# A change to a kernel

A Trainium2 kernel in raw Bass. Each change is traced through the code before it is run; then its result is given, and at the end why.

## The inputs

From the reference program:

~~~python
kernel_name = 'mk_prb_d2_jaxref_r8_30dc58'
~~~

The reference program's inputs, by name, type and shape:

~~~text
L0_attn_x: float32 [8, 512, 128]
L0_attn_W_f: float32 [128, 128]
L0_attn_b_f: float32 [128]
L0_attn_W_i: float32 [128, 128]
L0_attn_b_i: float32 [128]
L0_attn_W_h: float32 [128, 128]
L0_attn_b_h: float32 [128]
L0_ffn_kernel: bfloat16 [128, 128]
L0_ffn_input_scale: float32 [1]
L0_ffn_kernel_scale: float32 [1]
L0_ffn_bias: bfloat16 [128]
L1_attn_in_proj_w: float32 [1032, 128]
L1_attn_conv_w: float32 [768, 1, 4]
L1_attn_conv_b: float32 [768]
L1_attn_dt_bias: float32 [4]
L1_attn_A_log: float32 [4]
L1_attn_D: float32 [4]
L1_attn_fc_D_w: float32 [4, 256]
L1_attn_norm_w: float32 [256]
L1_attn_out_proj_w: float32 [128, 256]
L1_ffn_gate_w: float32 [128, 8]
L1_ffn_w1: float32 [8, 128, 256]
L1_ffn_w2: float32 [8, 256, 128]
L1_ffn_w3: float32 [8, 128, 256]
~~~

## The kernel

This version passes the check below. Parts that the changes do not touch are left out, as marked.

~~~python
from contextlib import ExitStack
import numpy as np
import concourse.bass as bass
from concourse import mybir
P = 128
B, S, D = 8, 512, 128
NT = S // P
TILES = B * NT
# ... lines 9 to 14 stand in the diff
SLOT_TILES = (B * S * TOP + E * (P - 1)) // P + 1
EPS = 1e-5
CLAMP = 40.0
FP8_MIN = 2.0 ** -6
FP8_MAGIC = 1.5 * 2.0 ** 20
# ... lines 20 to 26 stand in the diff
IDENT, AFTER, BEFORE, UPTO, FROM, ONES = range(6)
def shape_constants():
    k = np.arange(P)[:, None]
    j = np.arange(P)[None, :]
    return np.stack([k == j, k > j, k < j, k <= j, k >= j, k + j >= 0], 1).astype(np.float32)
ROUTE_GAP, ROUTE_BOTH, ROUTE_ALL = 14, 15, 43
EX_LAST = (SLOT_TILES - 1) // DEEP * DEEP
def unit(u):
# ... lines 35 to 41 stand in the diff
        def sem(name):
            return ctx.enter_context(nc.semaphore(name))
        bank = [ctx.enter_context(nc.psum_tensor(f"bank{i}", [P, 512], F32)) for i in range(8)]
        conv_ps = bank[0:2]
# ... lines 46 to 48 left out
        state_ps = bank[5]
        tm_ps = [bank[5], bank[2], bank[3], bank[4]]
        l0a_ps, l0b_ps = bank[6], bank[7]
        x_all = sb("x_all", [P, TILES, D])
        logits = sb("logits", [P, TILES, E])
        cst = sb("cst", [P, 6, P])
        ident, ones = cst[:, IDENT, :], cst[:, ONES, :]
        wg = sb("wg", [P, 3, P])
        bg = sb("bg", [P, 3])
        kq = sb("kq", [P, P], BF16)
        kraw = sb("kraw", [P, P], BF16)
        b8 = sb("b8", [P, 1], BF16)
# ... lines 61 to 68 stand in the diff
        dcol = sb("dcol", [P, CT])
        wfd = sb("wfd", [P, CT, INNER])
        nw = sb("nw", [P, CT])
        wout = sb("wout", [P, CT, D])
# ... lines 73 to 88 left out
        val = sb("val", [P, S])
        hT = sb("hT", [P, S])
        xq16 = sb("xq16", [P, S], BF16)
        xqs = sb("xqs", [P, S])
        magic = sb("magic", [P, S])
        xqr = sb("xqr", [P, S])
        xq = sb("xq", [P, S], BF16)
# ... lines 96 to 101 stand in the diff
        xtm = sb("xtm", [P, NT, INNER])
        btm = sb("btm", [P, 2, NT, P])
        dtr = sb("dtr", [P, NT, 2 * HEADS])
        dtc = sb("dtc", [P, NT, 2 * HEADS])
        dt = sb("dt", [P, NT, 2 * HEADS])
        adt = sb("adt", [P, NT, 2 * HEADS])
        ea = sb("ea", [P, 4, NT, HEADS])
        xdt = sb("xdt", [P, 2, NT, INNER])
        gm = sb("gm", [P, 2, NT, P])
        seg = sb("seg", [P, 2, HEADS, P])
        dec = sb("dec", [P, 2, HEADS, P])
        mm_ = sb("mm_", [P, 2, HEADS, P])
        xdd = sb("xdd", [P, 2, INNER])
        state = sb("state", [P, 2, INNER])
        stt_ = sb("stt_", [P, INNER])
        yo = sb("yo", [P, INNER])
        yt = sb("yt", [P, 2, INNER])
# ... lines 119 to 130 stand in the diff
        def reuse(n):
            taken[0] += n
# ... lines 133 to 148 left out
        slot = sb("slot", [P, TOP, TILES], U32)
        tile_ef = sb("tile_ef", [P, SLOT_TILES])
        tile_e = sb("tile_e", [P, SLOT_TILES], I32)
        ids = sb("ids", [P, TOP, TILES, 1], I32)
        spare = sb("spare", [P, PAY])
# ... lines 154 to 166 stand in the diff
        lh_r, cd_r, ed_r, ld_r, spd_r, li_r, gt_r = (sem(n) for n in ("lh_r", "cd_r", "ed_r", "ld_r", "spd_r", "li_r", "gt_r"))
        g_r, v_r, h_r = sem("g_r"), sem("v_r"), sem("h_r")
        q_v, q_p, ffn_mm, y_r, yb_r, hs_r = (sem(n) for n in ("q_v", "q_p", "ffn_mm", "y_r", "yb_r", "hs_r"))
        trh, x1_r, xn2_r, tr2, uT_r, lg_mm, lg_r = (sem(n) for n in ("trh", "x1_r", "xn2_r", "tr2", "uT_r", "lg_mm", "lg_r"))
        dt_mm, dt_v, dt_s, ea_mm, ea_r = (sem(n) for n in ("dt_mm", "dt_v", "dt_s", "ea_mm", "ea_r"))
        cv_mm, cv_r, tm_mm, tm_r, g_mm, gm_r, fd_mm, sk_r, nb_r, xdt_r = (
            sem(n) for n in ("cv_mm", "cv_r", "tm_mm", "tm_r", "g_mm", "gm_r", "fd_mm", "sk_r", "nb_r", "xdt_r"))
        seg_r, seg_mm, dec_r, m_r, xdd_r, yd_mm, st_mm, stp_r, st_r, yo_r, yt_r, sh_mm = (
            sem(n) for n in ("seg_r", "seg_mm", "dec_r", "m_r", "xdd_r", "yd_mm", "st_mm", "stp_r", "st_r", "yo_r", "yt_r", "sh_mm"))
        nbs_r, ya_r, yg_r, sq_r, ms_mm, ms_r, rms_r, pj_mm, acc_r = (
            sem(n) for n in ("nbs_r", "ya_r", "yg_r", "sq_r", "ms_mm", "ms_r", "rms_r", "pj_mm", "acc_r"))
        ld_w, ld_t, slots_zero, rows_st, ids_in = (
            sem(n) for n in ("ld_w", "ld_t", "slots_zero", "rows_st", "ids_in"))
        ld_stage, scattered, pair_in = ([sem(f"{n}{q}") for q in range(2)] for n in ("ld_stage", "scattered", "pair_in"))
        xe_in, y_out = ([sem(f"{n}{q}") for q in range(DEEP)] for n in ("xe_in", "y_out"))
        route, gap_exp, rank_mm = sem("route"), sem("gap_exp"), sem("rank_mm")
        xeT_mm, xeT_r, row_r, h_mm, sg_r, hid_r, hidT_mm, hidT_r, y_mm, ye_r = (
            sem(n) for n in ("xeT_mm", "xeT_r", "row_r", "h_mm", "sg_r", "hid_r", "hidT_mm", "hidT_r", "y_mm",
                             "ye_r"))
        carried = sem("carried")
        sum1, sum2, spare_r = sem("sum1"), sem("sum2"), sem("spare_r")
        per_batch = {1: [dt_mm, pj_mm, ea_mm, ea_r, ms_mm, ms_r, rms_r],
                     2: [dt_s, g_mm, gm_r, fd_mm, sk_r, nb_r, xdt_r, nbs_r, ya_r, yg_r, sq_r],
                     4: [tm_mm, tm_r, stp_r, acc_r],
                     5: [dt_v],
                     6: [xdd_r, st_mm, st_r, yo_r],
                     8: [cv_mm, cv_r, seg_r, seg_mm, dec_r, m_r, yd_mm, yt_r, sh_mm]}
# ... lines 194 to 217 stand in the diff
            sp.dma_start(spare[:, D:D + 1].bitcast(I32), spare_ids).then_inc(ld_t, 16)
            sp.dma_start(ids[:, :, :, 0], row_ids).then_inc(ld_t, 16)
            sp.dma_start(iota[:], iotas).then_inc(ld_t, 16)
            sp.wait_ge(ld_t, 48)
            sp.dma_start(slots_d.rearrange("(t p) w -> p t w", p=P),
                         spare[:].unsqueeze(1).to_broadcast([P, SLOT_TILES, PAY])).then_inc(slots_zero, 16)
            with sp.Fori(0, B) as b:
                sp.wait_ge(xn2_r, 4 * b + 4)
                sp.dma_start(rows_d[bass.ds(b * NT, NT), :, :].rearrange("t p d -> p t d"), xn[:]).then_inc(rows_st, 16)
            sp.wait_ge(rows_st, 16 * B)
            for b in range(B):
                if b >= 2:
                    sp.wait_ge(scattered[b % 2], 16 * NT * TOP * (b // 2))
# ... lines 231 to 246 left out
            for one in y_out:
                sp.wait_ge(one, 16 * SLOT_TILES // DEEP)
            by_token = pairs_d[0:B * S * TOP].rearrange("(g t p k) d -> g p t k d", p=P, k=TOP, t=NT)
            for b in range(B):
                if b >= 2:
                    sp.wait_ge(sum2, NT * (b - 1))
                sp.dma_start(pair[:, b % 2], by_token[b]).then_inc(pair_in[b % 2], 16)
                if b >= 1:
                    store(b - 1)
            store(B - 1)
            sp.wait_ge(out_st, 16 * B)
        @block.tensor
        def _(pe):
            def l0_transpose(b):
                pe.wait_ge(xn_r, 4 * b + 4)
                if not (isinstance(b, int) and b == 0):
                    pe.wait_ge(uT_r, b)
                for j in range(NT):
                    mm = nc.tensor.transpose(l0a_ps[:, j * P:(j + 1) * P], xn[:, j, :], ident)
                mm.then_inc(tr1, 1)
            def l0_gates(b, g):
                pe.wait_ge(xnT_r, b + 1)
                ps = (l0b_ps, l0a_ps, l0b_ps)[g]
                if g == 0 and not (isinstance(b, int) and b == 0):
# ... lines 271 to 273 left out
                nc.tensor.matmul(ps[:], wg[:, g, :], xnT[:], start=True, stop=True).then_inc(pre_mm, 1)
            def l0_ffn(b):
                pe.wait_ge(pre_r, 3 * b + 2)
                pe.wait_ge(q_p, 2 * b + 2)
                nc.tensor.matmul(l0a_ps[:], kq[:], xq[:], start=True, stop=True).then_inc(ffn_mm, 1)
            def l0_back(b):
                pe.wait_ge(pre_r, 3 * b + 3)
                pe.wait_ge(hs_r, b + 1)
                for j in range(NT):
                    mm = nc.tensor.transpose(l0b_ps[:, j * P:(j + 1) * P], hT[:, j * P:(j + 1) * P], ident)
                mm.then_inc(trh, 1)
            def l0_u(b):
                pe.wait_ge(y_r, b + 1)
                pe.wait_ge(xn2_r, 4 * b + 4)
                for j in range(NT):
# ... lines 289 to 294 stand in the diff
                    mm = nc.tensor.matmul(l0b_ps[:, j * E:(j + 1) * E], uT[:, 3 + j * P:3 + (j + 1) * P], gate[:],
                                          start=True, stop=True)
                mm.then_inc(lg_mm, 1)
            def mx_dt(b):
                pe.wait_ge(uT_r, b)
# ... lines 300 to 306 stand in the diff
                    pe.wait_ge(cv_r, 8 * b + n - 1)
# ... lines 308 to 320 stand in the diff
                pe.wait_ge(*((ms_r, b), (acc_r, 4 * b), (sk_r, 2 * b + 1), (sk_r, 2 * b + 2))[n])
                for q in range(4):
                    if n < 2:
                        c = 2 * n + q // 2
                        src = xs[:, q % 2, 1 + c * P:1 + (c + 1) * P]
                    else:
                        src = bc[:, 2 * (n - 2), q * P:(q + 1) * P]
                    mm = nc.tensor.transpose(tm_ps[n][:, q * P:(q + 1) * P], src, ident)
                mm.then_inc(tm_mm, 1)
            def mx_gram(b, d):
                pe.wait_ge(cv_r, 8 * b + 6)
                pe.wait_ge(tm_r, 4 * b + 3 + d)
                ps = (bank[3], bank[4])[d]
                for c in range(NT):
                    mm = nc.tensor.matmul(ps[:, c * P:(c + 1) * P], bc[:, 2 * d, c * P:(c + 1) * P],
# ... lines 336 to 344 left out
            def mx_skip(b, ct):
# ... lines 346 to 348 left out
                for k in range(CT):
                    mm = nc.tensor.matmul((bank[3], bank[4])[ct][:], wfd[:, k, ct * P:(ct + 1) * P], xs[:, k, 1:S + 1],
# ... lines 351 to 364 left out
            def mx_output(b, u):
# ... lines 366 to 376 left out
                for h in range(HEADS):
                    mm = nc.tensor.matmul(y_ps[:, INNER + h * HDIM:INNER + (h + 1) * HDIM], mm_[:, u % 2, h, :],
# ... lines 379 to 388 left out
            def mx_shift(b, u):
                d, c, _ = unit(u)
                pe.wait_ge(yt_r, 8 * b + u + 1)
                lo = c * P + (1 if d == 0 else -1)
                first, last = max(lo, 0), min(lo + P, S)
                for ct in range(CT):
                    mm = nc.tensor.matmul(conv_ps[ct][:, first:last], yt[:, u % 2, ct * P:(ct + 1) * P],
                                          cst[:, IDENT, first - lo:last - lo], start=False, stop=(u == STEPS - 1),
                                          skip_group_check=True)
                mm.then_inc(sh_mm, 1)
            def mx_project(b):
                pe.wait_ge(sq_r, 2 * b + 2)
# ... lines 401 to 407 stand in the diff
                for j in range(NT):
                    for ct in range(CT):
                        mm = nc.tensor.matmul(seg_ps[:, j * P:(j + 1) * P], yg[:, ct, j * P:(j + 1) * P], wout[:, ct, :],
                                              start=(ct == 0), stop=(ct == CT - 1))
                mm.then_inc(pj_mm, 1)
            def mixer(b, nxt):
                def l0(f, *a):
                    if nxt is not None:
                        f(nxt, *a)
# ... lines 417 to 462 left out
            def layer0(b):
                l0_transpose(b)
                for g in range(3):
                    l0_gates(b, g)
                l0_ffn(b)
                l0_back(b)
                l0_u(b)
                l0_logits(b)
# ... lines 471 to 490 left out
            def ex_hiddenT(i, n, first):
# ... lines 492 to 494 left out
                for f in range(CT):
                    mm = nc.tensor.transpose(bank[4 + n % 2][:, f * P:(f + 1) * P], hid[:, n % 2, f * P:(f + 1) * P], ident)
                mm.then_inc(hidT_mm, 1)
            def ex_out(i, n, first):
# ... lines 499 to 502 left out
                for f in range(CT):
                    mm = nc.tensor.matmul(bank[6 + n % 2][:, 0:D], hidT[:, n % 2, f * P:(f + 1) * P],
# ... lines 505 to 517 left out
            def experts():
                pe.wait_ge(acc_r, NT * (B + 1))
                pe.wait_ge(yg_r, 2 * (B + 1))
                pe.wait_ge(ms_r, B + 1)
# ... lines 522 to 526 left out
                with pe.Fori(1, EX_LAST // DEEP) as group:
                    for n in range(DEEP):
                        ex_step(group * DEEP + n, n)
# ... lines 530 to 543 stand in the diff
            mixer(B, None)
            experts()
        @block.vector
        def _(v):
            def norm_stats(b, half):
                if half == 1:
                    v.wait_ge(x1_r, b + 1)
                    v.memset(carrier[:], 0.0)
                for j in range(NT):
                    v.bn_stats(st[:, j, :], x_all[:, bass.ds(b * NT + j, 1), :]).then_inc(bst, 1)
                if half == 1 or not (isinstance(b, int) and b == 0):
                    v.wait_ge(rs, 2 * b + half)
                v.wait_ge(bst, 8 * b + 4 * half + 4)
                v.memset(carrier[:], 0.0)
                for j in range(NT):
                    v.bn_aggr(mv[:, j, :], st[:, j, :]).then_inc(bag, 1)
            def norm_apply(b, half):
                v.wait_ge(rs, 2 * b + half + 1)
                if half == 1:
                    v.wait_ge(tr1, b + 1)
                elif not (isinstance(b, int) and b == 0):
                    v.wait_ge(tr2, b)
                    v.wait_ge(rows_st, 16 * b)
                for j in range(NT):
                    v.tensor_scalar(xn[:, j, :], x_all[:, bass.ds(b * NT + j, 1), :].rearrange("p a d -> p (a d)"),
                                    mv[:, j, 0:1], rstd[:, j:j + 1],
                                    ALU.subtract, ALU.mult).then_inc((xn_r, xn2_r)[half], 1)
            def l0_clamps(b):
                v.wait_ge(pre_r, 3 * b + 2)
                v.tensor_scalar(cl[:, 0:2, :], pre[:, 0:2, :], CLAMP, None, ALU.min).then_inc(cl_r, 1)
                v.wait_ge(pre_r, 3 * b + 3)
                v.tensor_scalar(cl[:, 2, :], pre[:, 2, :], 0.0, None, ALU.min).then_inc(cl_r, 1)
            def l0_quantise(b):
                v.wait_ge(xnT_r, b + 1)
                if not (isinstance(b, int) and b == 0):
                    v.wait_ge(q_p, 2 * b)
                v.tensor_copy(xq16[:], xnT[:]).then_inc(q_v, 1)
                v.wait_ge(q_v, 4 * b + 1)
                v.tensor_scalar(xqs[:], xq16[:], iscale[:, 0:1], None, ALU.mult).then_inc(q_v, 1)
                v.wait_ge(q_v, 4 * b + 2)
                v.tensor_scalar(magic[:].bitcast(U32), xqs[:].bitcast(U32), 0x7F800000, None,
                                ALU.bitwise_and).then_inc(q_v, 1)
                v.wait_ge(q_v, 4 * b + 3)
                v.tensor_scalar(magic[:], magic[:], FP8_MIN, FP8_MAGIC, ALU.max, ALU.mult).then_inc(q_v, 1)
            def l0_softplus(b):
                v.wait_ge(ln_r, b + 1)
                v.tensor_tensor(ex[:, 0:2, :], pre[:, 0:2, :], ex[:, 0:2, :], ALU.max).then_inc(sp_r, 1)
                v.wait_ge(sp_r, b + 1)
                v.tensor_tensor(diff[:], ex[:, 0, :], ex[:, 1, :], ALU.subtract).then_inc(df_r, 1)
                v.wait_ge(df_r, b + 1)
                v.tensor_scalar(cld[:], diff[:], CLAMP, None, ALU.min).then_inc(cd_r, 1)
            def l0_gatelogs(b):
                v.wait_ge(ld_r, b + 1)
                v.tensor_tensor(lgt[:, 0, :], diff[:], cld[:], ALU.max).then_inc(spd_r, 1)
                v.wait_ge(spd_r, b + 1)
                v.tensor_tensor(lgt[:, 1, :], lgt[:, 0, :], diff[:], ALU.subtract).then_inc(li_r, 1)
            def l0_recur(b):
                v.wait_ge(gt_r, b + 1)
                v.scalar_tensor_tensor(val[:], pre[:, 2, :], 0.0, lgt[:, 2, :], ALU.max, ALU.add).then_inc(g_r, 1)
                v.wait_ge(g_r, b + 1)
                v.tensor_tensor(val[:], val[:], lgt[:, 1, :], ALU.mult).then_inc(v_r, 1)
                v.wait_ge(v_r, b + 1)
                v.tensor_tensor_scan(hT[:], lgt[:, 0, :], val[:], 1.0, ALU.mult, ALU.add).then_inc(h_r, 1)
                v.wait_ge(y_r, b + 1)
                v.tensor_scalar(y16b[:], y16[:], b8[:, 0:1], None, ALU.add).then_inc(yb_r, 1)
            def l0_residual(b):
# ... lines 610 to 615 stand in the diff
                              l0b_ps[:, 0:NT * E].rearrange("p (t e) -> p t e", t=NT)).then_inc(lg_r, 1)
            def mx_dt(b):
                v.wait_ge(dt_mm, b + 1)
                v.tensor_tensor(dtr[:], gram_ps[:, 0:NT * 8].rearrange("p (t e) -> p t e", t=NT),
                                dtb[:].unsqueeze(1).to_broadcast([P, NT, 8]), ALU.add).then_inc(dt_v, 1)
# ... lines 621 to 625 left out
                v.tensor_tensor(adt[:], dt[:], a_neg[:].unsqueeze(1).to_broadcast([P, NT, 8]), ALU.mult).then_inc(dt_v, 1)
# ... lines 627 to 670 left out
            def mx_state(b, u):
# ... lines 672 to 678 left out
                v.tensor_tensor(stt_[:].rearrange("p (h q) -> p h q", h=HEADS),
                                state[:, d, :].rearrange("p (h q) -> p h q", h=HEADS),
                                ea[:, 2 + d, c, :].unsqueeze(2).to_broadcast([P, HEADS, HDIM]), ALU.mult).then_inc(stp_r, 1)
                v.wait_ge(stp_r, 4 * b + u - 1)
                v.tensor_tensor(state[:, d, :], stt_[:], half, ALU.add).then_inc(st_r, 1)
            def mx_neighbours(b, ct):
                v.wait_ge(nb_r, 2 * b + ct + 1)
                v.wait_ge(sk_r, 2 * b + ct + 1)
                v.scalar_tensor_tensor(skip[:, ct, :], nb[:, ct, :], dcol[:, ct:ct + 1], skip[:, ct, :],
                                       ALU.mult, ALU.add).then_inc(nbs_r, 1)
            def mx_gate(b):
# ... lines 690 to 699 stand in the diff
                v.wait_ge(rms_r, b + 1)
                v.wait_ge(pj_mm, b + 1)
                for j in range(NT):
                    row = x_all[:, bass.ds((b - 1) * NT + j, 1), :].rearrange("p a d -> p (a d)")
                    v.scalar_tensor_tensor(row, seg_ps[:, j * P:(j + 1) * P], rms[:, j:j + 1], row,
                                           ALU.mult, ALU.add).then_inc(acc_r, 1)
            def mixer(b, nxt):
                def l0(f, *a):
                    if nxt is not None:
                        f(nxt, *a)
# ... lines 710 to 721 left out
                for u in range(STEPS):
# ... lines 723 to 729 left out
                    if u == 0:
                        l0(l0_softplus)
                    if u == 1:
                        l0(l0_gatelogs)
                    if u == 2:
                        l0(l0_recur)
                    if u == 4:
                        l0(l0_residual)
# ... lines 738 to 760 stand in the diff
                    steps[0] += 1
                    assert at is None or steps[0] == at, steps
                    ins.then_inc(route, 1)
                    v.wait_ge(route, steps[0])
                def over_e(x):
                    return x.unsqueeze(2).to_broadcast([P, TILES, E])
# ... lines 767 to 769 left out
                v.wait_ge(lg_r, B)
                then(v.tensor_scalar(rev[:], iota[:, 0:E], -1.0, float(E), ALU.mult, ALU.add))
                for k in range(TOP):
                    src = logits[:] if k == 0 else pos
# ... lines 774 to 843 left out
            def combine():
                for b in range(B):
                    v.wait_ge(pair_in[b % 2], 16 * (b // 2 + 1))
                    for k, done in enumerate((sum1, sum2)):
                        if k == 1:
                            v.wait_ge(sum1, NT * (b + 1))
                        for j in range(NT):
# ... lines 851 to 882 stand in the diff
            routing()
            mixer(B, None)
# ... lines 885 to 887 left out
        def _(s):
            act = nc.scalar.activation
            def l0_xnT(b):
                s.wait_ge(tr1, b + 1)
                if not (isinstance(b, int) and b == 0):
                    s.wait_ge(pre_mm, 3 * b)
                    s.wait_ge(q_v, 4 * b)
                act(xnT[:], l0a_ps[:], ACT.Copy).then_inc(xnT_r, 1)
            def l0_pre(b, g):
                s.wait_ge(pre_mm, 3 * b + g + 1)
                if g == 0 and not (isinstance(b, int) and b == 0):
                    s.wait_ge(g_r, b)
                act(pre[:, g, :], (l0b_ps, l0a_ps, l0b_ps)[g][:], ACT.Identity, bias=bg[:, g:g + 1],
                    scale=(1.0 if g == 2 else -1.0)).then_inc(pre_r, 1)
            def l0_exp1(b):
                s.wait_ge(cl_r, 2 * b + 2)
                act(ex, cl, ACT.Exp).then_inc(ex_r, 1)
                s.wait_ge(ex_r, b + 1)
                act(ex, ex, ACT.Ln, bias=1.0).then_inc(ln_r, 1)
            def l0_exp2(b):
                s.wait_ge(cd_r, b + 1)
                act(cld[:], cld[:], ACT.Exp).then_inc(ed_r, 1)
                s.wait_ge(ed_r, b + 1)
                act(cld[:], cld[:], ACT.Ln, bias=1.0).then_inc(ld_r, 1)
            def l0_exp3(b):
                s.wait_ge(li_r, b + 1)
                s.wait_ge(lh_r, b + 1)
                act(lgt, lgt, ACT.Exp, scale=-1.0).then_inc(gt_r, 1)
            def l0_y(b):
                s.wait_ge(ffn_mm, b + 1)
                if not (isinstance(b, int) and b == 0):
                    s.wait_ge(yb_r, b)
# ... lines 920 to 929 stand in the diff
                s.wait_ge(dt_s, 2 * b + 1)
                act(dtc[:], dtc[:], ACT.Ln, bias=1.0).then_inc(dt_s, 1)
            def mx_conv(b, n):
                s.wait_ge(cv_mm, 8 * b + n + 1)
# ... lines 934 to 938 left out
                if n == 6:
                    s.wait_ge(yg_r, 2 * b)
                ps = conv_ps[n % 2]
                if n >= 6:
                    act(zs[:, n - 6, :], ps[:], ACT.Silu).then_inc(cv_r, 1)
                    return
                q = CONV_ORDER[n]
                dst = xs[:, q, 1:S + 1] if q < CT else bc[:, q - CT, :]
                act(dst, ps[:], ACT.Silu, bias=cb[:, q:q + 1]).then_inc(cv_r, 1)
            def mx_timemajor(b, n):
# ... lines 949 to 951 left out
                dst = xtm[:, 2 * n:2 * n + 2, :] if n < 2 else btm[:, n - 2, :, :]
                act(dst.rearrange("p c n -> p (c n)"), tm_ps[n][:], ACT.Copy).then_inc(tm_r, 1)
            def mx_sums(b):
                s.wait_ge(ea_mm, b + 1)
                act(ea[:].rearrange("p a c h -> p (a c h)"), state_ps[:, 0:64], ACT.Exp).then_inc(ea_r, 1)
            def mx_decay(b, u):
# ... lines 958 to 960 left out
                    s.wait_ge(xdd_r, 6 * b + u - 1) if u < STEPS - 0 and u - 1 <= 6 else None
# ... lines 962 to 968 stand in the diff
                        f(nxt, *a)
                for n in range(2, 8):
                    mx_conv(b, n)
                    if n == 3:
                        l0(l0_xnT)
                    if n in (4, 5, 6):
                        l0(l0_pre, n - 4)
# ... lines 976 to 983 left out
                for u in range(STEPS):
# ... lines 985 to 990 left out
                    if u == 3:
                        l0(l0_exp3)
                l0(l0_uT)
# ... lines 994 to 997 left out
            def mx_head(b):
# ... lines 999 to 1013 stand in the diff
                    ex_xT(i + 1, (n + 1) % DEEP, known and i + 1 < 2)
                if not known or i < SLOT_TILES:
# ... lines 1016 to 1018 left out
                    act(sg[:, n % 2, :], bank[2 + n % 2][:, 0:F], ACT.Silu).then_inc(sg_r, 1)
                if not known or i >= 1:
# ... lines 1021 to 1023 left out
                    act(hidT[:, (n - 1) % 2, :], bank[4 + (n - 1) % 2][:, 0:F], ACT.Copy).then_inc(hidT_r, 1)
            def ex_xT(i, n, first):
# ... lines 1026 to 1028 left out
                act(xeT[:, n % 2, :], bank[n % 2][:, 0:P], ACT.Copy).then_inc(xeT_r, 1)
            def experts():
# ... lines 1031 to 1033 left out
                with s.Fori(1, EX_LAST // DEEP) as group:
                    for n in range(DEEP):
                        ex_step(group * DEEP + n, n)
# ... lines 1037 to 1051 stand in the diff
            s.wait_ge(route, ROUTE_GAP)
            act(weight[:, 1, :], weight[:, 1, :], ACT.Exp).then_inc(gap_exp, 1)
            mixer(B, None)
            experts()
        @block.gpsimd
        def _(g):
            def norm_rstd(b, half):
                g.wait_ge(bag, 8 * b + 4 * half + 4)
                g.tensor_tensor(vpe[:], mv[:, :, 1], eps[:], ALU.add).then_inc(var_e, 1)
                g.wait_ge(var_e, 2 * b + half + 1)
                g.tensor_tensor(rstd[:], vpe[:], half_neg[:], ALU.pow).then_inc(rs, 1)
            def l0_round(b):
                g.wait_ge(q_v, 4 * b + 4)
                g.tensor_tensor(xqr[:], xqs[:], magic[:], ALU.add).then_inc(q_p, 1)
                g.wait_ge(q_p, 2 * b + 1)
                if not (isinstance(b, int) and b == 0):
                    g.wait_ge(ffn_mm, b)
                g.tensor_tensor(xq[:], xqr[:], magic[:], ALU.subtract).then_inc(q_p, 1)
            def l0_candidate(b):
                g.wait_ge(ln_r, b + 1)
                if not (isinstance(b, int) and b == 0):
                    g.wait_ge(h_r, b)
                g.tensor_tensor(lgt[:, 2, :], ex[:, 2, :], cl[:, 2, :], ALU.subtract).then_inc(lh_r, 1)
            def l0_sum(b):
                g.wait_ge(h_r, b + 1)
                g.wait_ge(yb_r, b + 1)
                g.tensor_tensor(hT[:], hT[:], y16b[:], ALU.add).then_inc(hs_r, 1)
# ... lines 1079 to 1095 left out
            def mixer(b, nxt):
                def l0(f, *a):
                    if nxt is not None:
                        f(nxt, *a)
# ... lines 1100 to 1134 left out
            def ex_scatter(i, n):
                g.wait_ge(ye_r, i + 1)
                g.wait_ge(carried, i + 1)
                g.tensor_tensor(carrier_p[:], eps[:, 0:1], eps[:, 0:1], ALU.mult).then_inc(carried, 1)
                g.indirect_dma_start(pairs_d, bass.IndirectOffsetOnAxis(ap=to_row[:, n, :], axis=0),
                                     ye[:, n, :], None, bounds_check=B * S * TOP - 1,
                                     oob_is_err=False).then_inc(y_out[n], 16)
            def experts():
# ... lines 1143 to 1154 stand in the diff
                    g.sem_inc(one, per)
            g.memset(spare[:], 0.0).then_inc(spare_r, 1)
# ... lines 1157 to 1179 stand in the diff
           L1_ffn_gate_w, L1_ffn_w1, L1_ffn_w2, L1_ffn_w3):
    import concourse.bacc as bacc
# ... lines 1182 to 1212 left out
    aps = {k: nc.dram_tensor(f"in_{k}", v.shape, mybir.dt.from_np(v.dtype), kind="ExternalInput").ap()
           for k, v in ins.items()}
    out = nc.dram_tensor("out", (B, S, D), F32, kind="ExternalOutput").ap()
# ... lines 1216 to 1221 stand in the diff
~~~

## The check

Each version is built for the chip and then run in the instruction-level simulator with its race detector on. The run must end, and the outputs must be finite and agree with the reference within bounds. A version can fail by a data race, a semaphore race, a deadlock, NaN or inf, wrong values, a read of memory that it has not written, or a refusal by the build. The simulator fills memory that was never written with NaN and refuses most reads of bytes that still belong to an earlier tile.

## Change 1, to the kernel above

~~~diff
--- before.py
+++ after.py
@@ -9,6 +9,7 @@
 HEADS, HDIM = 4, 64
 INNER = HEADS * HDIM
 CT = INNER // P
+CONV = INNER + 4 * P
 TAPS = 4
 E, F = 8, 256
 TOP = 2
@@ -20,7 +21,8 @@
 STEPS = 2 * NT
 PAY = D + 4
 DEEP = 4
-F32, BF16, U32, I32 = mybir.dt.float32, mybir.dt.bfloat16, mybir.dt.uint32, mybir.dt.int32
+F32, F32R = mybir.dt.float32, mybir.dt.float32r
+BF16, U32, I32 = mybir.dt.bfloat16, mybir.dt.uint32, mybir.dt.int32
 ALU, ACT, AX = mybir.AluOpType, mybir.ActivationFunctionType, mybir.AxisListType
 XA, XB, BF_, CF_, BB_, CB_ = range(6)
 CONV_ORDER = [XA, XB, BF_, BB_, CF_, CB_]
@@ -35,7 +37,7 @@
     d, k = u % 2, u // 2
     return d, (k if d == 0 else NT - 1 - k), k
 def build(nc, x, w_gates, b_gates, w_fp8, s_in, s_w, b_fp8, w_inT, conv_w, conv_b, dt_bias, a_log, d_skip,
-          w_fd, norm_w, w_outT, gate_w, w13, w2, consts, iotas, row_ids, spare_ids, slots_d, pairs_d, rows_d, out, stop=0):
+          w_fd, norm_w, w_outT, gate_w, w13, w2, consts, iotas, row_ids, spare_ids, slots_d, pairs_d, rows_d, out):
     with ExitStack() as ctx:
         def sb(name, shape, dt=F32):
             return ctx.enter_context(nc.sbuf_tensor(name, shape, dt))
@@ -61,8 +63,11 @@
         scales = sb("scales", [P, 2])
         iscale = sb("iscale", [P, 2])
         sprod = sb("sprod", [P, 1])
-        w_in = sb("w_in", [P, 1032])
-        taps = sb("taps", [P, TAPS, 768])
+        w_in = sb("w_in", [P, INNER + CONV + 2 * HEADS])
+        wc_hi = sb("wc_hi", [P, TAPS, CONV], F32R)
+        wc_lo = sb("wc_lo", [P, TAPS, CONV], F32R)
+        wz_hi = sb("wz_hi", [P, INNER], F32R)
+        wz_lo = sb("wz_lo", [P, INNER], F32R)
         cb = sb("cb", [P, 6])
         dtb = sb("dtb", [P, 2 * HEADS])
         a_neg = sb("a_neg", [P, 2 * HEADS])
@@ -96,6 +101,8 @@
         y16 = sb("y16", [P, S], BF16)
         y16b = sb("y16b", [P, S], BF16)
         uT = sb("uT", [P, TAPS - 1 + S])
+        uT_hi = sb("uT_hi", [P, TAPS - 1 + S + 1], F32R)
+        uT_lo = sb("uT_lo", [P, TAPS - 1 + S + 1], F32R)
         xs = sb("xs", [P, CT, S + 2])
         bc = sb("bc", [P, 4, S])
         zs = sb("zs", [P, CT, S])
@@ -119,12 +126,11 @@
         nb = sb("nb", [P, CT, S])
         skip = sb("skip", [P, CT, S])
         yg = sb("yg", [P, CT, S])
-        ysum = sb("ysum", [P, CT, S])
-        sq = sb("sq", [P, CT, S])
         ms = sb("ms", [P, NT])
         rms = sb("rms", [P, NT])
         ws1 = sb("ws1", [P, E, 2 * F])
         ws2 = sb("ws2", [P, E, CT, D])
+        taps = ws1[:].rearrange("p e f -> p (e f)")[:, 0:TAPS * CONV].rearrange("p (k n) -> p k n", k=TAPS)
         iota = sb("iota", [P, SLOT_TILES])
         rev = sb("rev", [P, E])
         taken = [0]
@@ -154,13 +160,14 @@
         xe = sb("xe", [P, DEEP, PAY])
         xeT = sb("xeT", [P, 2, P])
         to_row = sb("to_row", [P, DEEP, 1], U32)
-        sg = sb("sg", [P, 2, F])
-        hid = sb("hid", [P, 2, F])
-        hidT = sb("hidT", [P, 2, F])
-        ye = sb("ye", [P, DEEP, D])
+        sg = seg[:].rearrange("p a h l -> p (a h l)")[:, 0:2 * F].rearrange("p (q f) -> p q f", q=2)
+        hid = dec[:].rearrange("p a h l -> p (a h l)")[:, 0:2 * F].rearrange("p (q f) -> p q f", q=2)
+        hidT = mm_[:].rearrange("p a h l -> p (a h l)")[:, 0:2 * F].rearrange("p (q f) -> p q f", q=2)
+        ye = yt[:].rearrange("p a (c d) -> p (a c) d", d=D)
         pair = xdt[:].rearrange("p d c (a w) -> p (d c a) w", w=D).rearrange("p (q t k) w -> p q t k w", q=2, k=TOP)
-        ld_x, ld_a, ld_b, out_st = sem("ld_x"), sem("ld_a"), sem("ld_b"), sem("out_st")
-        prep_v, prep_p, prep_s = sem("prep_v"), sem("prep_p"), sem("prep_s")
+        ld_x0, ld_x, ld_a, ld_b, out_st = sem("ld_x0"), sem("ld_x"), sem("ld_a"), sem("ld_b"), sem("out_st")
+        prep_v, prep_p, prep_s, prep_m, uh_r, ul_r = (
+            sem(n) for n in ("prep_v", "prep_p", "prep_s", "prep_m", "uh_r", "ul_r"))
         bst, bag, var_e, rs = sem("bst"), sem("bag"), sem("var_e"), sem("rs")
         xn_r, tr1, xnT_r, pre_mm, pre_r = sem("xn_r"), sem("tr1"), sem("xnT_r"), sem("pre_mm"), sem("pre_r")
         cl_r, ex_r, ln_r, sp_r, df_r = sem("cl_r"), sem("ex_r"), sem("ln_r"), sem("sp_r"), sem("df_r")
@@ -194,24 +201,26 @@
         block = ctx.enter_context(nc.Block())
         loads_a = [(cst[:], consts), (wg[:], w_gates), (bg[:], b_gates), (kraw[:], w_fp8), (b8[:], b_fp8),
                    (scales[:, 0:1], s_in.partition_broadcast(P)), (scales[:, 1:2], s_w.partition_broadcast(P))]
-        loads_b = [(w_in[:], w_inT), (taps[:], conv_w.partition_broadcast(P)), (cb[:], conv_b),
+        loads_b = [(w_in[:], w_inT), (taps, conv_w.partition_broadcast(P)), (cb[:], conv_b),
                    (dtb[:, 0:HEADS], dt_bias.partition_broadcast(P)), (dtb[:, HEADS:], dt_bias.partition_broadcast(P)),
                    (a_neg[:, 0:HEADS], a_log.partition_broadcast(P)), (a_neg[:, HEADS:], a_log.partition_broadcast(P)),
                    (dcol[:], d_skip), (wfd[:], w_fd), (nw[:], norm_w), (wout[:], w_outT), (gate[:], gate_w)]
-        wc = taps
         @block.sync
         def _(sp):
             def store(b):
                 sp.wait_ge(sum2, NT * (b + 1))
                 sp.dma_start(out[b].rearrange("(t p) d -> p t d", p=P),
                              x_all[:, NT * b:NT * b + NT, :]).then_inc(out_st, 16)
-            for t, (dst, src) in enumerate(loads_a):
+            def load_x(b, done):
+                sp.dma_start(x_all[:, NT * b:NT * b + NT, :], x[b].rearrange("(t p) d -> p t d", p=P)).then_inc(done, 16)
+            load_x(0, ld_x0)
+            for dst, src in loads_a:
                 sp.dma_start(dst, src).then_inc(ld_a, 16)
-            for b in range(B):
-                sp.dma_start(x_all[:, NT * b:NT * b + NT, :], x[b].rearrange("(t p) d -> p t d", p=P)).then_inc(ld_x, 16)
-                if b == 0:
-                    for dst, src in loads_b:
-                        sp.dma_start(dst, src).then_inc(ld_b, 16)
+            for dst, src in loads_b:
+                sp.dma_start(dst, src).then_inc(ld_b, 16)
+            for b in range(1, B):
+                load_x(b, ld_x)
+            sp.wait_ge(prep_m, 5)
             sp.dma_start(ws1[:], w13).then_inc(ld_w, 16)
             sp.dma_start(ws2[:], w2).then_inc(ld_w, 16)
             sp.wait_ge(spare_r, 1)
@@ -289,6 +298,8 @@
                     mm = nc.tensor.transpose(l0a_ps[:, j * P:(j + 1) * P], xn[:, j, :], ident)
                 mm.then_inc(tr2, 1)
             def l0_logits(b):
+                if isinstance(b, int) and b == 0:
+                    pe.wait_ge(ld_b, 16 * len(loads_b))
                 pe.wait_ge(uT_r, b + 1)
                 pe.wait_ge(x1_r, b + 1)
                 for j in range(NT):
@@ -300,7 +311,7 @@
                 pe.wait_ge(gm_r, 2 * b)
                 for j in range(NT):
                     mm = nc.tensor.matmul(gram_ps[:, j * 8:(j + 1) * 8], uT[:, 3 + j * P:3 + (j + 1) * P],
-                                          w_in[:, 1024:1032], start=True, stop=True)
+                                          w_in[:, INNER + CONV:], start=True, stop=True)
                 mm.then_inc(dt_mm, 1)
             def mx_conv(b, n):
                 if n >= 2:
@@ -308,13 +319,22 @@
                 else:
                     pe.wait_ge(ya_r, 2 * b - 1 + n)
                 ps = conv_ps[n % 2]
+                if n == 0:
+                    pe.wait_ge(uh_r, b)
                 if n < 6:
-                    q = CONV_ORDER[n]
-                    for k in range(TAPS):
-                        mm = nc.tensor.matmul(ps[:], wc[:, k, q * P:(q + 1) * P], uT[:, k:k + S],
-                                              start=(k == 0), stop=(k == TAPS - 1))
+                    cols = slice(CONV_ORDER[n] * P, (CONV_ORDER[n] + 1) * P)
+                    hi, lo = ([w[:, k, cols] for k in range(TAPS)] for w in (wc_hi, wc_lo))
+                    first = 0
                 else:
-                    mm = nc.tensor.matmul(ps[:], w_in[:, (n - 6) * P:(n - 5) * P], uT[:, 3:3 + S], start=True, stop=True)
+                    cols = slice((n - 6) * P, (n - 5) * P)
+                    hi, lo = [wz_hi[:, cols]], [wz_lo[:, cols]]
+                    first = TAPS - 1
+                for part, (w, u) in enumerate(((hi, uT_hi), (lo, uT_hi), (hi, uT_lo))):
+                    if part == 2 and n == 0:
+                        pe.wait_ge(ul_r, b)
+                    for k, one in enumerate(w):
+                        mm = nc.tensor.matmul(ps[:], one, u[:, first + k:first + k + S],
+                                              start=(part == 0 and k == 0), stop=(part == 2 and k == len(w) - 1))
                 mm.then_inc(cv_mm, 1)
             def mx_timemajor(b, n):
                 pe.wait_ge(cv_r, 8 * b + 4)
@@ -401,7 +421,7 @@
                 pe.wait_ge(st_r, 6 * b + 6)
                 for j in range(NT):
                     for ct in range(CT):
-                        mm = nc.tensor.matmul(state_ps[:, j:j + 1], sq[:, ct, j * P:(j + 1) * P], cst[:, ONES, 0:1],
+                        mm = nc.tensor.matmul(state_ps[:, j:j + 1], skip[:, ct, j * P:(j + 1) * P], cst[:, ONES, 0:1],
                                               start=(ct == 0), stop=(ct == CT - 1))
                 mm.then_inc(ms_mm, 1)
                 pe.wait_ge(dec_r, 8 * b + 8)
@@ -530,14 +550,10 @@
                 for i in range(EX_LAST, SLOT_TILES + 2):
                     ex_step(i, i % DEEP)
             pe.wait_ge(ld_a, 16 * len(loads_a))
-            pe.wait_ge(prep_v, 10)
+            pe.wait_ge(prep_v, 3)
             pe.wait_ge(prep_p, 5)
-            pe.wait_ge(ld_b, 16 * len(loads_b))
             layer0(0)
-            if stop == 1:
-                with pe.Fori(1, B) as b:
-                    layer0(b)
-                return
+            pe.wait_ge(prep_m, 8)
             mx_head(1)
             with pe.Fori(1, B) as b:
                 mixer(b, b)
@@ -610,6 +626,12 @@
                 v.wait_ge(trh, b + 1)
                 rows = x_all[:, bass.ds(b * NT, NT), :]
                 v.tensor_tensor(rows, rows, l0b_ps[:].rearrange("p (t d) -> p t d", t=NT), ALU.add).then_inc(x1_r, 1)
+            def l0_rest(b):
+                v.wait_ge(uh_r, b + 1)
+                if not (isinstance(b, int) and b == 0):
+                    v.wait_ge(cv_mm, 8 * b + 8)
+                v.tensor_tensor(uT_lo[:, TAPS - 1:TAPS - 1 + S], uT[:, TAPS - 1:],
+                                uT_hi[:, TAPS - 1:TAPS - 1 + S].bitcast(F32), ALU.subtract).then_inc(ul_r, 1)
             def l0_logits(b):
                 v.wait_ge(lg_mm, b + 1)
                 v.tensor_copy(logits[:, bass.ds(b * NT, NT), :],
@@ -690,10 +712,10 @@
                 v.wait_ge(nbs_r, 2 * b + 2)
                 v.wait_ge(sh_mm, 8 * b + 8)
                 for ct in range(CT):
-                    v.tensor_tensor(ysum[:, ct, :], skip[:, ct, :], conv_ps[ct][:], ALU.add).then_inc(ya_r, 1)
+                    v.tensor_tensor(skip[:, ct, :], skip[:, ct, :], conv_ps[ct][:], ALU.add).then_inc(ya_r, 1)
                 for ct in range(CT):
                     v.wait_ge(ya_r, 2 * b + ct + 1)
-                    v.tensor_tensor(yg[:, ct, :], ysum[:, ct, :], zs[:, ct, :], ALU.mult).then_inc(yg_r, 1)
+                    v.tensor_tensor(yg[:, ct, :], skip[:, ct, :], zs[:, ct, :], ALU.mult).then_inc(yg_r, 1)
             def mx_finish(b):
                 v.wait_ge(ms_mm, b + 1)
                 v.tensor_scalar(ms[:], state_ps[:, 0:NT], 1.0 / INNER, EPS, ALU.mult, ALU.add).then_inc(ms_r, 1)
@@ -738,23 +760,12 @@
                         l0(norm_stats, 1)
                     if u == 5:
                         l0(norm_apply, 1)
+                l0(l0_rest)
                 mx_gate(b)
                 if nxt is not None:
                     mx_dt(b + 1)
                     l0_logits(nxt)
                 mx_finish(b)
-            def layer0(b):
-                norm_stats(b, 0)
-                norm_apply(b, 0)
-                l0_quantise(b)
-                l0_clamps(b)
-                l0_softplus(b)
-                l0_gatelogs(b)
-                l0_recur(b)
-                l0_residual(b)
-                norm_stats(b, 1)
-                norm_apply(b, 1)
-                l0_logits(b)
             def routing():
                 steps = [0]
                 def then(ins, at=None):
@@ -851,32 +862,51 @@
                             t = b * NT + j
                             v.scalar_tensor_tensor(x_all[:, t, :], pair[:, b % 2, j, k, :], weight[:, k, t:t + 1],
                                                    x_all[:, t, :], ALU.mult, ALU.add).then_inc(done, 1)
-            v.wait_ge(ld_a, 16 * len(loads_a))
-            v.reciprocal(iscale[:], scales[:]).then_inc(prep_v, 1)
-            v.tensor_tensor(sprod[:], scales[:, 0:1], scales[:, 1:2], ALU.mult).then_inc(prep_v, 1)
-            v.tensor_scalar(bg[:, 0:2], bg[:, 0:2], -1.0, None, ALU.mult).then_inc(prep_v, 1)
-            v.wait_ge(prep_v, 3)
-            v.tensor_scalar(xqs[:, 0:P], kraw[:], iscale[:, 1:2], None, ALU.mult).then_inc(prep_v, 1)
-            v.wait_ge(prep_v, 4)
-            v.tensor_scalar(magic[:, 0:P].bitcast(U32), xqs[:, 0:P].bitcast(U32), 0x7F800000, None,
-                            ALU.bitwise_and).then_inc(prep_v, 1)
-            v.wait_ge(prep_v, 5)
-            v.tensor_scalar(magic[:, 0:P], magic[:, 0:P], FP8_MIN, FP8_MAGIC, ALU.max, ALU.mult).then_inc(prep_v, 1)
+            def prep_fp8():
+                v.wait_ge(ld_a, 16 * len(loads_a))
+                v.reciprocal(iscale[:], scales[:]).then_inc(prep_v, 1)
+                v.tensor_tensor(sprod[:], scales[:, 0:1], scales[:, 1:2], ALU.mult).then_inc(prep_v, 1)
+                v.tensor_scalar(bg[:, 0:2], bg[:, 0:2], -1.0, None, ALU.mult).then_inc(prep_v, 1)
+                v.wait_ge(prep_v, 3)
+                v.tensor_scalar(xqs[:, 0:P], kraw[:], iscale[:, 1:2], None, ALU.mult).then_inc(prep_v, 1)
+                v.wait_ge(prep_v, 4)
+                v.tensor_scalar(magic[:, 0:P].bitcast(U32), xqs[:, 0:P].bitcast(U32), 0x7F800000, None,
+                                ALU.bitwise_and).then_inc(prep_v, 1)
+                v.wait_ge(prep_v, 5)
+                v.tensor_scalar(magic[:, 0:P], magic[:, 0:P], FP8_MIN, FP8_MAGIC, ALU.max, ALU.mult).then_inc(prep_v, 1)
+            def prep_mixer_a():
+                v.wait_ge(ld_b, 16 * len(loads_b))
+                v.tensor_tensor(taps, taps, w_in[:, INNER:INNER + CONV].unsqueeze(1).to_broadcast([P, TAPS, CONV]),
+                                ALU.mult).then_inc(prep_m, 1)
+                v.tensor_copy(wz_hi[:], w_in[:, 0:INNER]).then_inc(prep_m, 1)
+            def prep_mixer_b():
+                v.wait_ge(prep_m, 3)
+                v.tensor_tensor(wc_lo[:], taps, wc_hi[:].bitcast(F32), ALU.subtract).then_inc(prep_m, 1)
+                v.tensor_tensor(wz_lo[:], w_in[:, 0:INNER], wz_hi[:].bitcast(F32), ALU.subtract).then_inc(prep_m, 1)
+                for ct in range(CT):
+                    v.tensor_scalar(wout[:, ct, :], wout[:, ct, :], nw[:, ct:ct + 1], None, ALU.mult).then_inc(prep_m, 1)
+                v.wait_ge(prep_s, 1)
+                v.tensor_scalar(a_neg[:], a_neg[:], -1.0, None, ALU.mult).then_inc(prep_m, 1)
+            v.wait_ge(ld_x0, 16)
+            v.wait_ge(prep_p, 1)
+            norm_stats(0, 0)
+            prep_fp8()
+            norm_apply(0, 0)
             v.wait_ge(prep_p, 5)
-            v.wait_ge(ld_b, 16 * len(loads_b))
-            for k in range(TAPS):
-                last = v.tensor_tensor(taps[:, k, :], taps[:, k, :], w_in[:, INNER:INNER + 768], ALU.mult)
-            last.then_inc(prep_v, 1)
-            for ct in range(CT):
-                v.tensor_scalar(wout[:, ct, :], wout[:, ct, :], nw[:, ct:ct + 1], None, ALU.mult).then_inc(prep_v, 1)
-            v.wait_ge(prep_s, 1)
-            v.tensor_scalar(a_neg[:], a_neg[:], -1.0, None, ALU.mult).then_inc(prep_v, 1)
-            v.wait_ge(ld_x, 16 * B)
-            layer0(0)
-            if stop == 1:
-                with v.Fori(1, B) as b:
-                    layer0(b)
-                return
+            l0_quantise(0)
+            l0_clamps(0)
+            prep_mixer_a()
+            l0_softplus(0)
+            l0_gatelogs(0)
+            prep_mixer_b()
+            l0_recur(0)
+            l0_residual(0)
+            norm_stats(0, 1)
+            norm_apply(0, 1)
+            l0_rest(0)
+            l0_logits(0)
+            v.wait_ge(ld_x, 16 * (B - 1))
+            v.wait_ge(prep_m, 8)
             mx_dt(1)
             with v.Fori(1, B) as b:
                 mixer(b, b)
@@ -920,10 +950,15 @@
                 act(y16[:], l0a_ps[:], ACT.Identity, bias=0.0, scale=sprod[:, 0:1]).then_inc(y_r, 1)
             def l0_uT(b):
                 s.wait_ge(tr2, b + 1)
-                if not (isinstance(b, int) and b == 0) and stop != 1:
+                if not (isinstance(b, int) and b == 0):
                     s.wait_ge(cv_mm, 8 * b + 8)
                     s.wait_ge(lg_mm, b)
                 act(uT[:, TAPS - 1:], l0a_ps[:], ACT.Copy).then_inc(uT_r, 1)
+                if not (isinstance(b, int) and b == 0):
+                    s.wait_ge(ul_r, b)
+                else:
+                    s.wait_ge(uT_r, 1)
+                act(uT_hi[:, TAPS - 1:TAPS - 1 + S], uT[:, TAPS - 1:], ACT.Copy).then_inc(uh_r, 1)
             def mx_dt(b):
                 s.wait_ge(dt_v, 5 * b + 2)
                 act(dtc[:], dtc[:], ACT.Exp).then_inc(dt_s, 1)
@@ -962,7 +997,7 @@
                 act(dec[:, u % 2, :, :].rearrange("p h l -> p (h l)"), seg_ps[:], ACT.Exp).then_inc(dec_r, 1)
             def mx_squares(b, ct):
                 s.wait_ge(yg_r, 2 * b + ct + 1)
-                act(sq[:, ct, :], yg[:, ct, :], ACT.Square).then_inc(sq_r, 1)
+                act(skip[:, ct, :], yg[:, ct, :], ACT.Square).then_inc(sq_r, 1)
             def mixer(b, nxt):
                 def l0(f, *a):
                     if nxt is not None:
@@ -999,15 +1034,6 @@
                 mx_dt(b)
                 mx_conv(b, 0)
                 mx_conv(b, 1)
-            def layer0(b):
-                l0_xnT(b)
-                for g in range(3):
-                    l0_pre(b, g)
-                l0_exp1(b)
-                l0_exp2(b)
-                l0_exp3(b)
-                l0_y(b)
-                l0_uT(b)
             def ex_step(i, n):
                 known = isinstance(i, int)
                 if not known or i + 1 < SLOT_TILES:
@@ -1037,15 +1063,19 @@
                 for i in range(EX_LAST, SLOT_TILES + 1):
                     ex_step(i, i % DEEP)
             nc.scalar.preload_act_table_set("natural_log_exp_and_others")
+            s.wait_ge(prep_v, 3)
+            l0_xnT(0)
+            for g in range(3):
+                l0_pre(0, g)
+            l0_exp1(0)
             s.wait_ge(ld_b, 16 * len(loads_b))
             act(a_neg[:], a_neg[:], ACT.Exp).then_inc(prep_s, 1)
-            s.wait_ge(prep_v, 3)
-            s.wait_ge(prep_p, 5)
-            layer0(0)
-            if stop == 1:
-                with s.Fori(1, B) as b:
-                    layer0(b)
-                return
+            s.wait_ge(prep_m, 2)
+            l0_exp2(0)
+            act(wc_hi[:], taps, ACT.Copy).then_inc(prep_m, 1)
+            l0_exp3(0)
+            l0_y(0)
+            l0_uT(0)
             mx_head(1)
             with s.Fori(1, B) as b:
                 mixer(b, b)
@@ -1143,12 +1173,6 @@
                 with g.Fori(0, SLOT_TILES // DEEP) as group:
                     for n in range(DEEP):
                         ex_scatter(group * DEEP + n, n)
-            def layer0(b):
-                norm_rstd(b, 0)
-                l0_round(b)
-                l0_candidate(b)
-                l0_sum(b)
-                norm_rstd(b, 1)
             g.sem_inc(carried, 1)
             for per, sems in per_batch.items():
                 for one in sems:
@@ -1157,23 +1181,23 @@
             g.memset(eps[:], EPS)
             g.memset(half_neg[:], -0.5).then_inc(prep_p, 1)
             g.memset(zero16[:], 0.0).then_inc(prep_p, 1)
-            g.memset(uT[:, 0:TAPS - 1], 0.0)
+            for u in (uT, uT_hi, uT_lo):
+                g.memset(u[:, 0:TAPS - 1].bitcast(F32), 0.0)
             g.memset(xs[:, :, 0:1], 0.0)
             g.memset(xs[:, :, S + 1:S + 2], 0.0).then_inc(prep_p, 1)
+            norm_rstd(0, 0)
             g.wait_ge(prep_v, 6)
             g.tensor_tensor(xqr[:, 0:P], xqs[:, 0:P], magic[:, 0:P], ALU.add).then_inc(prep_p, 1)
             g.wait_ge(prep_p, 4)
             g.tensor_tensor(kq[:], xqr[:, 0:P], magic[:, 0:P], ALU.subtract).then_inc(prep_p, 1)
-            layer0(0)
-            if stop == 1:
-                with g.Fori(1, B) as b:
-                    layer0(b)
-                return
+            l0_round(0)
+            l0_candidate(0)
+            l0_sum(0)
+            norm_rstd(0, 1)
             with g.Fori(1, B) as b:
                 mixer(b, b)
             mixer(B, None)
             experts()
-STOP = 0
 def kernel(L0_attn_x, L0_attn_W_f, L0_attn_b_f, L0_attn_W_i, L0_attn_b_i, L0_attn_W_h, L0_attn_b_h, L0_ffn_kernel,
            L0_ffn_input_scale, L0_ffn_kernel_scale, L0_ffn_bias, L1_attn_in_proj_w, L1_attn_conv_w, L1_attn_conv_b,
            L1_attn_dt_bias, L1_attn_A_log, L1_attn_D, L1_attn_fc_D_w, L1_attn_norm_w, L1_attn_out_proj_w,
@@ -1216,6 +1240,6 @@
     slots_d = nc.dram_tensor("slots", (SLOT_TILES * P, PAY), F32, kind="Internal").ap()
     pairs_d = nc.dram_tensor("pairs", (B * S * TOP + P, D), F32, kind="Internal").ap()
     rows_d = nc.dram_tensor("rows", (TILES, P, D), F32, kind="Internal").ap()
-    build(nc, **aps, slots_d=slots_d, pairs_d=pairs_d, rows_d=rows_d, out=out, stop=STOP)
+    build(nc, **aps, slots_d=slots_d, pairs_d=pairs_d, rows_d=rows_d, out=out)
     r = run(nc, [{f"in_{k}": v for k, v in ins.items()}], core_ids=[0])
     return r.results[0]["out"]
~~~

### Trace

1. The hunks, in the diff's order.
- Constants: CONV = 256 + 512 = 768, and F32R is named. `stop` leaves `build`.
- SBUF: `w_in` is again 256 + 768 + 8 = 1032 wide. `taps` becomes a view of `ws1`. `wc_hi`, `wc_lo`, `wz_hi`, `wz_lo`, `uT_hi` and `uT_lo` are new F32R tensors. `ysum` and `sq` go. `sg`, `hid`, `hidT` and `ye` become views of `seg`, `dec`, `mm_` and `yt`.
- Semaphores: `ld_x0`, `prep_m`, `uh_r` and `ul_r` are new.
- SP: batch 0 is loaded first, and `ws1` waits for `prep_m` 5.
- PE: `ld_b` moves to `l0_logits(0)`. `mx_conv` becomes three products. The mean square reads `skip`. The `prep_v` wait drops to 3, and a `prep_m` 8 wait is added.
- DVE: `l0_rest` is new, `mx_gate` works in place in `skip`, and the start is interleaved.
- ACT: `l0_uT` writes `uT_hi`, squares go to `skip`, and the start is interleaved.
- Pool: new memsets, and `norm_rstd(0, 0)` moves earlier.

2. Sizes. The view takes 4 * 768 = 3072 of the 8 * 512 = 4096 words of `ws1`. Added bytes per partition are 24576 + 2048 + 2 * 516 * 4 = 30752. Removed are 12288 (`taps`), 8192 (`ysum`, `sq`), 6144 (`sg`, `hid`, `hidT`) and 2048 (`ye`), 28672 in all. Growth is 2080 bytes; the full total cannot be formed because declarations are left out.

3. Do the `prep_m` counts admit a mistaken wait? DVE gives 2 in `prep_mixer_a` and then stops at `v.wait_ge(prep_m, 3)`. ACT waits for 2 and gives the third with `wc_hi`. DVE then gives `wc_lo` 4, `wz_lo` 5, `wout` 6 and 7, `a_neg` 8. SP's wait for 5 comes after both reads of `taps`: `wc_hi` had to finish for 3, and DVE, which the Trainium skill's TensorE page calls strict FIFO, reaches 5 with `wz_lo`. The overwrite of `ws1` is ordered.

4. Can the interleaved start lock up? DVE needs `ld_x0` and `prep_p` 1, and gives `bst` 4 and `bag` 4. Pool's `norm_rstd(0, 0)` needs `bag` 4, after `prep_p` 3. DVE's `prep_fp8` needs only `ld_a`, and gives `prep_v` 6. Pool then gives `prep_p` 5. PE has `prep_v` 3 and `prep_p` 5 and runs the transposes on `xn_r` 4.
ACT gives `pre_r` 3, DVE clamps, ACT gives `ln_r`. ACT's `prep_m` 2 comes from `prep_mixer_a`, which precedes `l0_softplus`. `l0_exp2` takes `cd_r` from softplus, and `l0_gatelogs` takes `ld_r` from `l0_exp2`. `prep_mixer_b` takes 3 from `wc_hi`, which follows `l0_exp2`. `l0_recur` takes `gt_r` from `l0_exp3`, next on ACT. No cycle. `eps` and `half_neg` are ordered before their use through `prep_p` 1, then DVE, then `bag`.

5. Is `uT_hi` or `uT_lo` read before it is written? Columns 0 to 2 come from `g.memset(u[:, 0:TAPS - 1].bitcast(F32), 0.0)`, ahead of `prep_p` 3. Columns 3 to 514 come from ACT and DVE. The farthest moving read is `first + k + S` = 3 + 512 = 515, exclusive, so column 515 is never touched. For mixer trip b = 1, `pe.wait_ge(uh_r, b)` asks for the one increment of batch 0, and `ul_r` likewise; neither is in `per_batch`, and both count from zero. These agree. Whether the builder objects to an F32-typed memset under an F32R operand is something the Trainium skill does not say.

6. The overwrite hazards of `l0_uT(b)` for b = 1. `s.wait_ge(cv_mm, 8 * b + 8)` asks for 16, with 8 pre-incremented, so all eight convolutions of this trip have finished. Convolution 0 passed `ul_r` 1, hence `l0_rest(0)` has read `uT` and `uT_hi`. `lg_mm` 1 covers the logits' read. Overwriting both buffers is ordered against PE and DVE.

7. The read after write inside `l0_uT`. The pair is `act(uT[:, TAPS - 1:], l0a_ps[:], ACT.Copy).then_inc(uT_r, 1)` followed by `act(uT_hi[:, TAPS - 1:TAPS - 1 + S], uT[:, TAPS - 1:], ACT.Copy)`. Does a wait stand between them that covers the first?
For b = 0 it is `s.wait_ge(uT_r, 1)`, met only by the first act. Closed for b = 0.
For the Fori trips, `b` is not an int, so the other branch is taken: `s.wait_ge(ul_r, b)`. At b = 1 this asks for 1, which `l0_rest(0)` gave before the loop's convolutions could finish. At b = 4 it asks for 4, given in trip 3; at b = 7 for 7, given in trip 6. Each is already met, by step 6, before the `uT` act even starts. It says nothing about the `uT` write of this trip.

8. Could anything else order that pair? `uT_r` b + 1 is waited by PE in `l0_logits` and by no instruction of ACT between the two acts. `uh_r` is given by the second act itself. There is no other ACT instruction between them. Queue order alone is not completion: the Trainium skill's VectorE page reports that a same-engine read after write without a semaphore gives stale data, and includes a ScalarE accumulator output read stale as the next op's scale. The kernel itself puts a wait between such pairs elsewhere, as `s.wait_ge(ex_r, b + 1)` in `l0_exp1`. All 512 columns of `uT` are written and read back unordered, in each of trips 1 to 7. This is a data race on SBUF.

9. `l0_rest(b)` on DVE reads `uT` and `uT_hi` after `uh_r` b + 1. It overwrites `uT_lo` after `cv_mm` 8b + 8. Its `uh_r` comes from ACT's `l0_uT(b)`, which needs `tr2`, made by PE from `norm_apply` at u = 5, earlier on DVE. No lock.

10. The `skip` reuse. `mx_gate` adds in place and gives `ya_r`, the product waits for it and gives `yg_r`, and ACT's square waits for `yg_r` before overwriting. PE's `ms_mm` reads it behind `sq_r` 2b + 2. The next writer of `skip` stands in left-out lines; the skip matmuls that feed it follow `ms_mm` on PE, which completes in program order. No fault shows.

11. The expert views. `sg`, `hid`, `hidT` and `ye` are touched only after PE enters `experts()`, behind `acc_r` NT * (B + 1). By then the projections, and the mixer's reads of `seg`, `mm_` and `yt` on PE before them, are over. The printed lines show no conflict.

12. Weighing. The build question of step 5 is open but unsupported. The unordered ACT pair of steps 7 and 8 is present on every schedule from trip b = 1. The forecast is that the race detector reports `uT` written and read by ACT with no semaphore between, ahead of any comparison of values.

Verdict before the run: it fails with a data race (chance of passing: 10 in 100).

### Result

The version failed with a data race.

~~~text
RaceCondition: Single-core race (core 0)
READ(uT) without proper synchronization with prior op WRITE(uT) which is Activation instruction #48, but this READ is only synchronized with Activation instructions through #47.
Prior Instruction I-2675 : ACT Activation wait:S[lg_mm]>=R[Activation_Activation___fori_2532_i_snap_2535] out=[dt.float32@uT_set+3:[[515, 128], [1, 512]]] in=[dt.float32@bank6_set:[[512, 128], [1, 512]], 0, 1, 0] func=ActivationFunctionType.Copy  update:S[uT_r]++1
Current Instruction I-2677 : ACT Activation wait:S[ul_r]>=R[Activation_Activation___fori_2532_i_snap_2535] out=[dt.float32r@uT_hi_set+3:[[516, 128], [1, 512]]] in=[dt.float32@uT_set+3:[[515, 128], [1, 512]], 0, 1, 0] func=ActivationFunctionType.Copy  update:S[uh_r]++1
~~~

## Trying a fix

Steps 7 and 8 found it. I-2675 is the `uT` act giving `uT_r`, Activation #48; I-2677 is the `uT_hi` act, synchronized only through #47. Its `ul_r` wait counts an earlier trip's `l0_rest`. A repair can supply `uT_r` at `b + 1` in every trip.

~~~diff
--- before.py
+++ after.py
@@ -957,6 +957,5 @@
                 if not (isinstance(b, int) and b == 0):
                     s.wait_ge(ul_r, b)
-                else:
-                    s.wait_ge(uT_r, 1)
+                s.wait_ge(uT_r, b + 1)
                 act(uT_hi[:, TAPS - 1:TAPS - 1 + S], uT[:, TAPS - 1:], ACT.Copy).then_inc(uh_r, 1)
             def mx_dt(b):
~~~

`uT_r` rises once per batch and is absent from `per_batch`, so `b + 1` is reached only when this batch's `uT` act completes. That act is already queued ahead of the wait, so no lock arises, and the `ul_r` wait stays. The printed lines show no second unordered pair. The remaining risk is a fault hidden behind the first: reuse of `skip` or the expert views in left-out lines, or the precision of the three-part product. Chance of passing: 85 in 100.

The patched version passed the check.

The run confirms that a wait for `uT_r` at `b + 1` clears the reported race, and the check finds nothing behind it; the patched version was not run on a chip. The patch cures the fault. It gives up no part of the change, only the unordered start of the second act. The repair need not use `uT_r`: any wait that is met only after this batch's `uT` act has completed would order the pair. The `uT_r` wait for batch 0 keeps its value, and the `ul_r` wait stays in the loop.

## Why change 1 failed

A read needs a wait that covers its writer, or on one engine a wait or an explicit drain between the two, even when both run on one engine: the race detector demands it, and the stale reads cited in step 8 are of this kind. Before the change no printed ACT line read `uT` back; its printed readers are on PE and wait for `uT_r`.

Harm on a chip is unclear, not run. The ScalarE case that step 8 cites is an accumulator output used as the next op's `scale`; this pair is two full-length ACT copies whose columns are read in the order written, so whether the second would read stale data is open.

The trace in hindsight. The forecast was right. Steps 7 and 8 decided it and hold. Step 9 tested `l0_rest` only for a lock. In the patched version its wait for `uh_r` also covers the `uT` write, because the second act itself waits for that write. Steps 10 and 11 lean on left-out mixer and expert lines. The patched version keeps the F32R memsets, the new tensors, the `prep_m` counts and the reused `skip`, so its pass settles, for the check, step 5's builder doubt, step 2's space and step 4's order of the start. The trace named no second fault, and the run showed none.

To carry over. When an instruction is added that reads what an earlier one on the same engine wrote, check in each branch, first trip and loop trips alike, that a wait or an explicit drain covers that very write; a wait for a count that was already reached before the write does not.
